# A change to a kernel

A Trainium2 kernel in raw Bass. Each change is traced through the code before it is run; then its result is given, and at the end why.

## The inputs

From the reference program:

~~~python
kernel_name = 'mk_vit_tower_cls_d1_tok_img256_59db6a'
~~~

The reference program's inputs, by name, type and shape:

~~~text
x: float32 [16, 3, 384, 384]
cls_tok: float32 [1, 1, 256]
L0_tok_conv_w: float32 [256, 3, 16, 16]
L0_tok_conv_b: float32 [256]
L0_tok_ln_w: float32 [256]
L0_tok_ln_b: float32 [256]
L0_tok_qkv_w: float32 [768, 256]
L0_tok_qkv_b: float32 [768]
L0_tok_proj_w: float32 [256, 256]
L0_tok_proj_b: float32 [256]
L0_tok_ff_w1: float32 [1024, 256]
L0_tok_ff_b1: float32 [1024]
L0_tok_ff_w2: float32 [256, 1024]
L0_tok_ff_b2: float32 [256]
L0_attn_W0: float32 [512, 256]
L0_attn_b0: float32 [512]
L0_attn_W1: float32 [512, 256]
L0_attn_b1: float32 [512]
L0_ffn_router_w1: float32 [256, 128]
L0_ffn_router_b1: float32 [128]
L0_ffn_router_w2: float32 [128, 6]
L0_ffn_router_b2: float32 [6]
L0_ffn_expert_w1: float32 [6, 256, 256]
L0_ffn_expert_b1: float32 [6, 256]
L0_ffn_expert_w2: float32 [6, 256, 256]
L0_ffn_expert_b2: float32 [6, 256]
L0_ffn_expert_w3: float32 [6, 256, 256]
L0_ffn_expert_b3: float32 [6, 256]
~~~

## The kernel

This version passes the check below. Parts that the changes do not touch are left out, as marked.

~~~python
from contextlib import ExitStack
import numpy as np
import concourse.bass as bass
from concourse import mybir
ALU = mybir.AluOpType
ACT = mybir.ActivationFunctionType
AX_X = mybir.AxisListType.X
F32 = mybir.dt.float32
F16 = mybir.dt.float16
U32 = mybir.dt.uint32
P = 128
IMAGES, CHANNELS, SIDE, PATCH = 16, 3, 384, 16
D = 256
M = D // P
PATCHES = (SIDE // PATCH) ** 2
TOKENS = IMAGES * PATCHES
SEQ = PATCHES + 1
KP = CHANNELS * PATCH * PATCH // P
HF = 1024
MH = HF // P
HEADS, WINDOW = 8, 64
HD = D // HEADS
EXPERTS = 6
ROUTER = D // 2
N = 384
CH = 2
STEPS = TOKENS // (N * CH)
PAIRS = N // (2 * WINDOW)
WINDOWS = N // WINDOW
VALUES = 2
VROWS = WINDOWS // VALUES * 4
POSITIONS = 3
assert (N * POSITIONS) % PATCHES == 0
HALF = [SEQ - SEQ // 2, SEQ // 2]
START = [0, HALF[0]]
TILES = 3
TILE = [HALF[0] // TILES + 1, HALF[1] // TILES]
TSTEP = HALF[1] // TILES
WS = 64.0
INV = 1.0 / WS
EPS = 1e-5
def _columns(sizes):
    at, out = 0, {}
    for name, size in sizes:
        out[name] = at
        at += size
    return out, at
WA, WA_COLS = _columns([("conv", KP * D), ("ff1", M * HF), ("ff2", MH * D), ("qkv", M * 3 * D), ("proj", M * D)])
WB, WB_COLS = _columns([("gru0", M * 2 * D), ("gru1", M * 2 * D), ("router1", M * ROUTER),
                        ("expert1", EXPERTS * M * D), ("expert2", EXPERTS * M * D), ("expert3", EXPERTS * M * D)])
BC, BC_COLS = _columns([("conv", M), ("ln_w", M), ("ln_b", M), ("ff1", MH), ("ff2", M), ("qkv", 3 * M), ("proj", M),
                        ("gru0", 2 * M), ("gru1", 2 * M), ("router1", 1), ("expert1", EXPERTS * M),
                        ("expert2", EXPERTS * M), ("router2", EXPERTS), ("router2_w", EXPERTS), ("cls", M)])
WA_PARTS = [(0, KP * D), (WA["ff1"], M * HF), (WA["ff2"], MH * D), (WA["qkv"], M * 3 * D), (WA["proj"], M * D)]
WB_PART = WB_COLS // 15
GROUPS = {"patches": 1, "conv": M, "mean": 1, "var": 1, "up0": MH, "up1": MH, "down0": M, "down1": M,
          "query_key": 2 * M, "value": VALUES, "score": PAIRS, "turn": PAIRS, "mix": PAIRS, "proj": M}
def entry(stage, c, lo=0, hi=None, ahead=0):
    return stage, c, lo, GROUPS[stage] if hi is None else hi, ahead
TOKENIZER = [
    entry("up0", 1, 0, 2), entry("down0", 0), entry("up0", 1, 2, 4), entry("query_key", 0), entry("up0", 1, 4, 6),
    entry("value", 0), entry("score", 0), entry("up0", 1, 6, 8), entry("down0", 1, 0, 1), entry("turn", 0),
    entry("down0", 1, 1, 2), entry("mix", 0), entry("patches", 0, ahead=1),
    entry("query_key", 1), entry("value", 1), entry("proj", 0), entry("score", 1), entry("up1", 0, 0, 4),
    entry("turn", 1), entry("up1", 0, 4, 8), entry("mix", 1), entry("down1", 0), entry("proj", 1),
    entry("patches", 1, ahead=1),
    entry("conv", 0, ahead=1), entry("mean", 0, ahead=1), entry("up1", 1, 0, 3), entry("var", 0, ahead=1),
    entry("up1", 1, 3, 8),
    entry("up0", 0, 0, 2, 1), entry("down1", 1), entry("up0", 0, 2, 5, 1),
    entry("conv", 1, ahead=1), entry("mean", 1, ahead=1), entry("up0", 0, 5, 7, 1), entry("var", 1, ahead=1),
    entry("up0", 0, 7, 8, 1),
]
GROUPS.update({"mean1": 1, "var1": 1, "gru0": 2 * M, "gru1": 2 * M, "mixed": 0, "mean2": 1, "var2": 1, "router1": 1,
               "router2": 1, "weights": 1, "share": EXPERTS})
LAG2, LAG3 = 1, 3
def expert_steps():
    for n in range(EXPERTS + LAG3):
        if n < EXPERTS:
            yield 1, n
        if 0 <= n - LAG2 < EXPERTS:
            yield 2, n - LAG2
        if 0 <= n - LAG3 < EXPERTS:
            yield 3, n - LAG3
# ... lines 84 to 96 left out
LAYER = layer_phase(0, 0) + layer_phase(1, 1)
def parts_of(body):
    return {"first": [e for e in body if e[4]], "body": body, "last": [e for e in body if not e[4]]}
def rotate(body, places, repeats, start=None, has=lambda stage, n: True):
    filled = dict(start or {p: 0 for p in places})
    plans = {}
# ... lines 103 to 107 left out
    for part, seq in sequences.items():
# ... lines 109 to 112 left out
            if k >= len(places):
                before = seq[k - len(places)]
            elif part == "first":
                before = None
            else:
                before = ends[p][:3] + (ends[p][3] - 1,)
            plan[s, c, n] = (p, filled[p] + k // len(places), uses[p] if part == "body" else 0, before)
        plans[part] = plan
        for p in places:
            filled[p] += uses[p] * (repeats - 1 if part == "body" else 1)
    return plans, filled
TOKENIZER_SIGNALS = {
    "raw_hi": 1, "raw_lo": 1, "conv_out": M, "mean_out": 1, "squared": 1, "var_out": 1, "inverse": 1, "normed": 1,
    "affine": M, "residual": 1, "x0_hi": 1, "x0_lo": 1, "up0_out": MH, "up0_hi": MH, "up0_lo": MH, "down0_out": M,
    "down0_hi": M, "down0_lo": M, "query_key_out": 2 * M, "q_hi": M, "q_lo": M, "k_lo": M, "v_hi": VALUES,
    "value_out": VALUES, "score_top": PAIRS, "score_out": PAIRS, "prob_exp": PAIRS, "prob_sum": PAIRS,
    "prob_rec": PAIRS, "prob_out": PAIRS, "turn_hi": PAIRS, "turn_out": PAIRS, "mix_out": PAIRS, "mix_hi": PAIRS,
    "mix_lo": PAIRS, "proj_out": M, "attended": M, "x1_hi": M, "x1_lo": M, "up1_out": MH, "up1_hi": MH,
    "up1_lo": MH, "down1_out": M, "tokens_out": M,
}
FULL_USERS = {"query_key": "k_lo", "up0": "up0_lo", "up1": "up1_lo", "down0": "down0_lo", "mix": "mix_lo",
              "proj": "attended", "down1": "tokens_out"}
RING = 2
def full_signal(stage, n):
    if stage == "query_key":
        return ("q_lo", n) if n < M else ("k_lo", n - M)
    return FULL_USERS[stage], n
ROUTE_STEPS = 19
LAYER_SIGNALS = {
# ... lines 142 to 151 left out
def build_program(nc, patches, pos, wa, wb, cols, b3, ident, out, images=IMAGES):
    steps = images * PATCHES // (N * CH)
    tok = nc.dram_tensor("tokens_dram", (P, M, TOKENS), F32, kind="Internal").ap()
    with ExitStack() as whole:
        def sb(ctx, name, shape, dt=F32):
            return ctx.enter_context(nc.sbuf_tensor(name, shape, dt))
        def sem(name):
            return whole.enter_context(nc.semaphore(name))
# ... lines 160 to 163 left out
        col = sb(whole, "col", [P, BC_COLS])
        ncol = sb(whole, "ncol", [P, BC_COLS])
        epsc = sb(whole, "epsc", [P, 1])
        scale = sb(whole, "scale", [P, 1])
        ones = sb(whole, "ones", [P, P])
# ... lines 169 to 175 left out
        bank = [whole.enter_context(nc.psum_tensor("bank%d" % b, [P, 512], F32)) for b in range(8)]
        consts_loaded, consts_made = sem("consts_loaded"), sem("consts_made")
        wa_loaded = [sem("wa_loaded%d" % n) for n in range(len(WA_PARTS))]
# ... lines 179 to 184 left out
        S = {n: sem(n) for n in TOKENIZER_SIGNALS}
        half_loaded = [sem("half_loaded%d" % c) for c in range(CH)]
        out_stored = [sem("out_stored%d" % c) for c in range(CH)]
        L = {n: sem(n) for n in LAYER_SIGNALS}
        def count(signals, name, t, n=0):
            return signals[name] * (t + CH) + n + 1
        def weight(block, base, k, width, a, b):
            return block[:, base + k * width + a:base + k * width + b]
        def bias(table, name, m, a=0, b=P):
            return table[a:b, BC[name] + m:BC[name] + m + 1]
        def product(pe, o, terms):
            for k, ((wh, wl), (xh, xl)) in enumerate(terms):
                pe.matmul(o, wh, xh, start=(k == 0), stop=False)
                pe.matmul(o, wh, xl, start=False, stop=False)
                mm = pe.matmul(o, wl, xh, start=False, stop=(k == len(terms) - 1))
            return mm
        plan_a, filled = rotate(TOKENIZER, list(range(8)), steps, has=lambda stage, n: stage != "patches")
        plan_b, _ = rotate(LAYER, list(range(6)), images, filled, has=lambda stage, n: stage != "expert3")
        plan_full, full_uses = rotate(TOKENIZER, list(range(RING)), steps, has=lambda stage, n: stage in FULL_USERS)
        def run_parts(eng, repeats, part, settle=None):
            part(-1, "first")
            if settle is not None:
                settle()
            with eng.Fori(0, repeats - 1) as i:
                part(i, "body")
            part(repeats - 1, "last")
        with ExitStack() as ctx:
            raw = sb(ctx, "raw", [P, CH, KP * N])
            table = sb(ctx, "table", [P, CH, M * N])
            pat_h = sb(ctx, "pat_h", [P, CH, KP * N], F16)
            pat_l = sb(ctx, "pat_l", [P, CH, KP * N], F16)
            z = sb(ctx, "z", [P, CH, M, N])
            res = sb(ctx, "res", [P, CH, M, N])
            vexp_h = sb(ctx, "vexp_h", [P, CH, WINDOWS * 4, 2 * HD], F16)
            vexp_l = sb(ctx, "vexp_l", [P, CH, WINDOWS * 4, 2 * HD], F16)
            kexp_h = sb(ctx, "kexp_h", [P, M, WINDOWS, 4, WINDOW], F16)
            kexp_l = sb(ctx, "kexp_l", [P, M, WINDOWS, 4, WINDOW], F16)
            with ExitStack() as first:
                wraw = sb(first, "wraw", [P, 2, M * HF])
                block = first.enter_context(nc.Block())
                @block.sync
                def _(sp):
                    sp.dma_start(wraw[:, 0, 0:WA_PARTS[0][1]], wa[:, 0:WA_PARTS[0][1]]).then_inc(wa_loaded[0], 16)
                    for c in range(CH):
                        sp.dma_start(raw[:, c, :], patches[c]).then_inc(raw_loaded[c], 16)
                        sp.dma_start(table[:, c, :], pos[c]).then_inc(table_loaded[c], 16)
                    for src, dst in ((cols, col[:, :]), (ident, idf[:, :]), (b3, b3raw[:, :])):
                        sp.dma_start(dst, src).then_inc(consts_loaded, 16)
                    for n, (a, size) in enumerate(WA_PARTS):
                        if n == 0:
                            continue
                        if n >= 2:
                            sp.wait_ge(wa_lo, n - 1)
                        sp.dma_start(wraw[:, n % 2, 0:size], wa[:, a:a + size]).then_inc(wa_loaded[n], 16)
                @block.scalar
                def _(act):
                    for n, (a, size) in enumerate(WA_PARTS):
                        act.wait_ge(wa_loaded[n], 16)
                        act.activation(wah[:, a:a + size], wraw[:, n % 2, 0:size], ACT.Copy, scale=WS).then_inc(wa_hi, 1)
                @block.vector
                def _(dve):
                    for name, per in TOKENIZER_SIGNALS.items():
                        dve.sem_inc(S[name], per * CH)
                    for name, per in LAYER_SIGNALS.items():
                        dve.sem_inc(L[name], per * CH)
                    for c in range(CH):
                        dve.sem_inc(tokens_stored[c], 16)
                        dve.sem_inc(out_stored[c], 16)
                    for n, (a, size) in enumerate(WA_PARTS):
                        dve.wait_ge(wa_hi, n + 1)
                        dve.scalar_tensor_tensor(wal[:, a:a + size], wraw[:, n % 2, 0:size], WS, wah[:, a:a + size],
                                                 ALU.mult, ALU.subtract).then_inc(wa_lo, 1)
                @block.gpsimd
                def _(pool):
                    pool.memset(ones[:, :], 1.0 / D).then_inc(consts_made, 1)
                    pool.memset(epsc[:, :], EPS).then_inc(consts_made, 1)
                    pool.memset(scale[:, :], WS).then_inc(consts_made, 1)
                    for t in (kexp_h, kexp_l, vexp_h, vexp_l):
                        pool.memset(t[:], 0.0).then_inc(consts_made, 1)
                    pool.wait_ge(consts_loaded, 48)
                    pool.tensor_scalar(ncol[:, :], col[:, :], -1.0, None, ALU.mult).then_inc(consts_made, 1)
                    pool.tensor_copy(idh[:, :], idf[:, :]).then_inc(consts_made, 1)
                    pool.tensor_copy(sel[:, :], b3raw[:, D:D + EXPERTS * P]).then_inc(consts_made, 1)
                    pool.tensor_scalar(b3raw[:, 0:D], b3raw[:, 0:D], WS, None, ALU.mult).then_inc(consts_made, 1)
                    pool.wait_ge(consts_made, 11)
                    pool.tensor_copy(b3h[:, :], b3raw[:, 0:D]).then_inc(consts_made, 1)
                    pool.wait_ge(consts_made, 12)
                    pool.tensor_tensor(b3l[:, :], b3raw[:, 0:D], b3h[:, :], ALU.subtract).then_inc(consts_made, 1)
            with ExitStack() as second:
                hid_h = sb(second, "hid_h", [P, CH, MH, N], F16)
                hid_l = sb(second, "hid_l", [P, CH, MH, N], F16)
                x_h = sb(second, "x_h", [P, CH, M, N], F16)
                x_l = sb(second, "x_l", [P, CH, M, N], F16)
# ... lines 278 to 287 left out
                def at(name, t, n=0):
                    return count(TOKENIZER_SIGNALS, name, t, n)
                def product_of(eng, i, part, key):
                    b, k, step, _ = plan_a[part][key]
                    eng.wait_ge(bank_full[b], i * step + k + 1)
                    return bank[b]
                @block.sync
                def _(sp):
                    with sp.Fori(0, steps - 1) as i:
                        for c in range(CH):
                            sp.wait_ge(S["raw_lo"], at("raw_lo", CH * i + c))
                            sp.dma_start(raw[:, c, :], patches[bass.ds(CH * i + CH + c, 1)].rearrange("a p n -> (a p) n")
                                         ).then_inc(raw_loaded[c], 16)
                        for c in range(CH):
                            sp.wait_ge(S["residual"], at("residual", CH * i + c))
                            sp.dma_start(table[:, c, :], pos[bass.ds(CH * i + CH + c, 1)].rearrange("a p n -> (a p) n")
                                         ).then_inc(table_loaded[c], 16)
                        for c in range(CH):
                            sp.wait_ge(S["tokens_out"], at("tokens_out", CH * i + c, M - 1))
                            sp.dma_start(tok[:, :, bass.ds((CH * i + c) * N, N)], z[:, c, :, :]).then_inc(tokens_stored[c], 16)
                    for c in range(CH):
                        sp.wait_ge(S["tokens_out"], at("tokens_out", CH * (steps - 1) + c, M - 1))
                        sp.dma_start(tok[:, :, (CH * (steps - 1) + c) * N:(CH * steps - CH + c + 1) * N], z[:, c, :, :]
                                     ).then_inc(tokens_stored[c], 16)
                    for c in range(CH):
                        sp.wait_ge(tokens_stored[c], 16 * steps + 16)
                @block.gpsimd
                def _(pool):
                    with pool.Fori(0, WB_COLS // WB_PART) as n:
                        cut = bass.ds(n * WB_PART, WB_PART)
                        pool.dma_start(wbraw[:, :], wb[:, cut]).then_inc(wb_loaded, 16)
                        pool.wait_ge(wb_loaded, 16 * n + 16)
                        pool.tensor_tensor(wbraw[:, :], wbraw[:, :], scale[:, 0:1].broadcast_to([P, WB_PART]),
                                           ALU.mult).then_inc(wb_scaled, 1)
                        pool.wait_ge(wb_scaled, n + 1)
                        pool.tensor_copy(wbh[:, cut], wbraw[:, :]).then_inc(wb_hi, 1)
                        pool.wait_ge(wb_hi, n + 1)
                        pool.tensor_tensor(wbl[:, cut], wbraw[:, :], wbh[:, cut], ALU.subtract).then_inc(wb_lo, 1)
                        pool.wait_ge(wb_lo, n + 1)
                @block.tensor
                def _(pe):
                    def stages(i, part):
                        def group(key, ready=None):
                            b, _, _, before = plan_a[part][key]
                            s = None if before is None else before[0]
                            if ready is not None:
                                pe.wait_ge(S[ready[0]], at(*ready))
                            if s is not None and (ready is None or ready[0] != s + "_out"):
                                pe.wait_ge(S[s + "_out"], at(s + "_out", CH * (i + before[3]) + before[1], before[2]))
                            return bank[b], bank_full[b]
                        def linear(stage, c, lo, hi, ready, name, ktiles, width, xh, xl):
                            for m in range(lo, hi):
                                o, filled = group((stage, c, m), ready if m == lo else None)
                                product(pe, o[:, 0:N], [
                                    ([weight(w, WA[name], k, width, m * P, m * P + P) for w in (wah, wal)], (xh(k), xl(k)))
                                    for k in range(ktiles)]).then_inc(filled, 1)
                        for stage, c, lo, hi, ahead in parts_of(TOKENIZER)[part]:
                            t = CH * (i + ahead) + c
                            xs = (lambda k, c=c: x_h[:, c, k, :]), (lambda k, c=c: x_l[:, c, k, :])
                            if stage == "conv":
                                linear(stage, c, lo, hi, ("raw_lo", t), "conv", KP, D, lambda k: pat_h[:, c, k * N:(k + 1) * N],
                                       lambda k: pat_l[:, c, k * N:(k + 1) * N])
                            elif stage in ("mean", "var"):
                                src, ready = (z, ("conv_out", t, M - 1)) if stage == "mean" else (res, ("squared", t))
                                o, filled = group((stage, c, 0), ready)
                                for m in range(M):
                                    mm = pe.matmul(o[:, 0:N], ones[:, :], src[:, c, m, :], start=(m == 0), stop=(m == M - 1))
                                mm.then_inc(filled, 1)
                            elif stage in ("up0", "up1"):
                                ready = ("x0_lo", t) if stage == "up0" else ("x1_lo", t, M - 1)
                                linear(stage, c, lo, hi, ready, "ff1", M, HF, *xs)
                            elif stage in ("down0", "down1"):
                                ready = ("up0_lo" if stage == "down0" else "up1_lo", t, MH - 1)
                                linear(stage, c, lo, hi, ready, "ff2", MH, D, lambda k: hid_h[:, c, k, :], lambda k: hid_l[:, c, k, :])
                            elif stage == "query_key":
                                linear(stage, c, lo, hi, ("down0_lo", t, M - 1), "qkv", M, 3 * D, *xs)
                            elif stage == "value":
                                for n in range(lo, hi):
                                    o, filled = group((stage, c, n))
                                    for w in range(WINDOWS // VALUES):
                                        a = (n * (WINDOWS // VALUES) + w) * WINDOW
                                        for r in range(2):
                                            mm = product(pe, o[r * 64:r * 64 + 64, w * P:w * P + P], [
# ... lines 371 to 373 left out
                                                for k in range(M)])
                                    mm.then_inc(filled, 1)
                            elif stage == "score":
                                pe.wait_ge(S["q_lo"], at("q_lo", t, M - 1))
                                pe.wait_ge(S["k_lo"], at("k_lo", t, M - 1))
                                for p in range(lo, hi):
                                    o, filled = group((stage, c, p))
                                    for w in range(2):
                                        a = (2 * p + w) * WINDOW
                                        for f in range(M):
                                            mm = product(pe, o[w * WINDOW:(w + 1) * WINDOW, f * 256:(f + 1) * 256], [
                                                ([x[:, c, f, a:a + WINDOW] for x in (q_h, q_l)],
                                                 [x[:, f, 2 * p + w, :, :].rearrange("p a b -> p (a b)") for x in (kexp_h, kexp_l)])])
                                    mm.then_inc(filled, 1)
                            elif stage == "turn":
                                for p in range(lo, hi):
                                    o, filled = group((stage, c, p), ("prob_out", t, p))
                                    for h in range(4):
                                        mm = pe.transpose(o[:, h * P:(h + 1) * P],
                                                          prob[:, c, p, 2 * h:2 * h + 2, :].rearrange("p a b -> p (a b)"), idf[:, :])
                                    mm.then_inc(filled, 1)
                            elif stage == "mix":
                                for p in range(lo, hi):
                                    o, filled = group((stage, c, p), ("turn_out", t, p))
                                    for h in range(4):
                                        for w in range(2):
                                            r = (h % 2) * 2 * HD
                                            a = (h // 2) * P + w * WINDOW
                                            mm = product(pe, o[r:r + 2 * HD, a:a + WINDOW], [
                                                ([x[:, c, (2 * p + w) * 4 + h, :] for x in (vexp_h, vexp_l)],
                                                 [x[:, p, h, w * WINDOW:(w + 1) * WINDOW] for x in (pt_h, pt_l)])])
                                    mm.then_inc(filled, 1)
                            elif stage == "proj":
                                linear(stage, c, lo, hi, ("mix_lo", t, PAIRS - 1), "proj", M, D, *xs)
                    def settle():
                        pe.wait_ge(S["up0_out"], at("up0_out", 0, MH - 1))
                        pe.wait_ge(S["var_out"], at("var_out", 1))
                    run_parts(pe, steps, stages, settle)
                @block.scalar
                def _(act):
                    act.wait_ge(consts_made, 13)
                    def stages(i, part):
                        def keep(key):
                            r, _, _, before = plan_full[part][key]
                            if before is not None:
                                name, n = full_signal(before[0], before[2])
                                act.wait_ge(S[name], at(name, CH * (i + before[3]) + before[1], n))
                            return full[:, r, :]
                        for stage, c, lo, hi, ahead in parts_of(TOKENIZER)[part]:
                            t = CH * (i + ahead) + c
                            if stage == "conv":
                                act.wait_ge(tokens_stored[c], 16 * (i + ahead) + 16)
                                for m in range(lo, hi):
                                    o = product_of(act, i, part, (stage, c, m))
                                    act.activation(z[:, c, m, :], o[:, 0:N], ACT.Identity, bias=bias(col, "conv", m),
                                                   scale=INV).then_inc(S["conv_out"], 1)
                            elif stage == "patches":
                                act.wait_ge(raw_loaded[c], 16 * (i + ahead) + 16)
                                act.activation(pat_h[:, c, :], raw[:, c, :], ACT.Copy).then_inc(S["raw_hi"], 1)
                            elif stage == "mean":
                                act.wait_ge(S["mean_out"], at("mean_out", t))
                                act.activation(res[:, c, :, :], z[:, c, :, :], ACT.Square).then_inc(S["squared"], 1)
                            elif stage == "var":
                                o = product_of(act, i, part, (stage, c, 0))
                                act.activation(std[:, c, :], o[:, 0:N], ACT.Sqrt, bias=epsc[:, 0:1]).then_inc(S["var_out"], 1)
                                act.wait_ge(S["normed"], at("normed", t))
                                for m in range(M):
                                    act.activation(res[:, c, m, :], z[:, c, m, :], ACT.Identity, bias=bias(col, "ln_b", m),
                                                   scale=bias(col, "ln_w", m)).then_inc(S["affine"], 1)
                            elif stage in ("up0", "up1"):
                                for m in range(lo, hi):
                                    f = keep((stage, c, m))
                                    o = product_of(act, i, part, (stage, c, m))
                                    act.activation(f, o[:, 0:N], ACT.Gelu_apprx_tanh, bias=bias(col, "ff1", m),
# ... lines 448 to 484 left out
                            elif stage == "mix":
                                for p in range(lo, hi):
# ... lines 487 to 491 left out
                                    a.then_inc(S["mix_out"], 1)
                    run_parts(act, steps, stages, lambda: act.wait_ge(S["up0_lo"], at("up0_lo", 0, MH - 1)))
                @block.vector
                def _(dve):
                    def stages(i, part):
                        def kept(key):
                            return full[:, plan_full[part][key][0], :]
                        def split(src, hi, lo, hi_name, lo_name, t, n=0):
                            dve.tensor_copy(hi, src).then_inc(S[hi_name], 1)
                            dve.wait_ge(S[hi_name], at(hi_name, t, n))
                            dve.tensor_tensor(lo, src, hi, ALU.subtract).then_inc(S[lo_name], 1)
                        for stage, c, lo, hi, ahead in parts_of(TOKENIZER)[part]:
                            t = CH * (i + ahead) + c
                            zc, rc = (x[:, c, :, :] for x in (z, res))
                            if stage == "patches":
                                dve.wait_ge(S["raw_hi"], at("raw_hi", t))
                                dve.tensor_tensor(pat_l[:, c, :], raw[:, c, :], pat_h[:, c, :], ALU.subtract).then_inc(S["raw_lo"], 1)
                            elif stage == "mean":
                                o = product_of(dve, i, part, (stage, c, 0))
                                dve.tensor_tensor(zc, zc, o[:, 0:N].unsqueeze(1).broadcast_to([P, M, N]),
                                                  ALU.subtract).then_inc(S["mean_out"], 1)
                            elif stage == "var":
                                dve.wait_ge(S["var_out"], at("var_out", t))
                                dve.reciprocal(std[:, c, :], std[:, c, :]).then_inc(S["inverse"], 1)
                                dve.wait_ge(S["inverse"], at("inverse", t))
                                dve.tensor_tensor(zc, zc, std[:, c, :].unsqueeze(1).broadcast_to([P, M, N]),
                                                  ALU.mult).then_inc(S["normed"], 1)
                                dve.wait_ge(S["affine"], at("affine", t, M - 1))
                                dve.wait_ge(table_loaded[c], 16 * (i + ahead) + 16)
                                dve.tensor_tensor(rc.rearrange("p m n -> p (m n)"), rc.rearrange("p m n -> p (m n)"),
                                                  table[:, c, :], ALU.add).then_inc(S["residual"], 1)
                                dve.wait_ge(S["residual"], at("residual", t))
                                split(rc, x_h[:, c, :, :], x_l[:, c, :, :], "x0_hi", "x0_lo", t)
# ... lines 525 to 555 left out
                            elif stage == "score":
                                for p in range(lo, hi):
                                    o = product_of(dve, i, part, (stage, c, p)).rearrange("p (h k) -> p h k", h=HEADS)
                                    dve.tensor_reduce(top[:, c, p, :], o, AX_X, ALU.max).then_inc(S["score_top"], 1)
                                    dve.wait_ge(S["score_top"], at("score_top", t, p))
                                    dve.tensor_tensor(prob[:, c, p, :, :], o, top[:, c, p, :].unsqueeze(2).broadcast_to([P, HEADS, WINDOW]),
                                                      ALU.subtract).then_inc(S["score_out"], 1)
                                for p in range(lo, hi):
                                    pr, rr = prob[:, c, p, :, :], rec[:, c, p, :]
                                    dve.wait_ge(S["prob_exp"], at("prob_exp", t, p))
                                    dve.tensor_reduce(rr, pr, AX_X, ALU.add).then_inc(S["prob_sum"], 1)
                                    dve.wait_ge(S["prob_sum"], at("prob_sum", t, p))
                                    dve.reciprocal(rr, rr).then_inc(S["prob_rec"], 1)
                                    dve.wait_ge(S["prob_rec"], at("prob_rec", t, p))
                                    dve.scalar_tensor_tensor(pr, pr, WS, rr.unsqueeze(2).broadcast_to([P, HEADS, WINDOW]),
                                                             ALU.mult, ALU.mult).then_inc(S["prob_out"], 1)
                            elif stage == "turn":
                                for p in range(lo, hi):
                                    dve.wait_ge(S["turn_hi"], at("turn_hi", t, p))
                                    b = plan_a[part][stage, c, p][0]
                                    hi, lo = (x[:, p, :, :].rearrange("p a b -> p (a b)") for x in (pt_h, pt_l))
                                    dve.tensor_tensor(lo, bank[b][:, :], hi, ALU.subtract).then_inc(S["turn_out"], 1)
                            elif stage == "mix":
                                for p in range(lo, hi):
# ... lines 580 to 582 left out
                            elif stage == "proj":
                                for m in range(lo, hi):
                                    dve.wait_ge(S["proj_out"], at("proj_out", t, m))
                                    dve.tensor_tensor(res[:, c, m, :], kept((stage, c, m)), res[:, c, m, :], ALU.add).then_inc(S["attended"], 1)
                                    dve.wait_ge(S["attended"], at("attended", t, m))
                                    if m == 0:
                                        product_of(dve, i, part, (stage, c, M - 1))
                                    split(res[:, c, m, :], x_h[:, c, m, :], x_l[:, c, m, :], "x1_hi", "x1_lo", t, m)
                            elif stage == "down1":
                                for m in range(lo, hi):
                                    dve.wait_ge(S["down1_out"], at("down1_out", t, m))
                                    dve.tensor_tensor(z[:, c, m, :], kept((stage, c, m)), res[:, c, m, :], ALU.add).then_inc(S["tokens_out"], 1)
                    run_parts(dve, steps, stages)
        with ExitStack() as ctx:
# ... lines 597 to 635 left out
            def at(name, t, n=0):
                return count(LAYER_SIGNALS, name, t, n)
            def product_of(eng, i, part, key):
                b, k, step, _ = plan_b[part][key]
                eng.wait_ge(bank_full[b], i * step + k + 1)
                return bank[b]
            def cut(c):
                return slice(START[c], START[c] + HALF[c])
            @block.sync
            def _(sp):
                first = [1, START[1]]
                size = [HALF[0] - 1, HALF[1]]
                for c in range(CH):
                    a = first[c]
                    sp.dma_start(hin[:, :, a:a + size[c]], tok[:, :, a - 1:a - 1 + size[c]]).then_inc(half_loaded[c], 16)
                def store(i, c):
                    sp.wait_ge(L["combined"], at("combined", CH * i + c, M - 1))
                    sp.dma_start(out[:, :, bass.ds(i * SEQ + START[c], HALF[c])], ob[:, :, cut(c)]).then_inc(out_stored[c], 16)
                def load(i, c):
                    sp.wait_ge(L["mixed"], at("mixed", CH * i + c))
                    a = first[c]
                    sp.dma_start(hin[:, :, a:a + size[c]], tok[:, :, bass.ds((i + 1) * PATCHES + a - 1, size[c])]
                                 ).then_inc(half_loaded[c], 16)
                with sp.Fori(0, images - 1) as i:
                    for c in range(CH):
                        load(i, c)
                    for c in range(CH):
                        store(i, c)
                for c in range(CH):
                    store(images - 1, c)
                for c in range(CH):
                    sp.wait_ge(out_stored[c], 16 * images + 16)
            @block.gpsimd
            def _(pool):
                pool.memset(chance[:], -1.0).then_inc(layer_consts, 1)
                for e in range(EXPERTS):
                    pool.memset(number[:, :, e:e + 1], float(e)).then_inc(layer_consts, 1)
            @block.tensor
            def _(pe):
                pe.wait_ge(layer_consts, 2 + EXPERTS)
                def stages(i, part):
                    def group(key, ready=None):
                        b, _, _, before = plan_b[part][key]
                        s = None if before is None else before[0]
                        if ready is not None:
                            pe.wait_ge(L[ready[0]], at(*ready))
                        if s is not None and (ready is None or ready[0] != s + "_out"):
                            pe.wait_ge(L[s + "_out"], at(s + "_out", CH * (i + before[3]) + before[1], before[2]))
                        return bank[b], bank_full[b]
                    for stage, c, lo, hi, ahead in parts_of(LAYER)[part]:
                        t = CH * (i + ahead) + c
                        w = HALF[c]
                        if stage[:-1] in ("mean", "var"):
                            if stage == "mean1":
                                pe.wait_ge(half_loaded[c], 16 * (i + ahead) + 16)
                                ready = None
                            else:
# ... lines 693 to 695 left out
                            for m in range(M):
                                mm = pe.matmul(o[:, 0:w], ones[:, :], src[:, m, cut(c)], start=(m == 0), stop=(m == M - 1))
                            mm.then_inc(filled, 1)
                        elif stage in ("gru0", "gru1"):
                            name = "norm1_lo" if stage == "gru0" else "state0_lo"
# ... lines 701 to 712 left out
                        elif stage == "router2":
                            o, filled = group(("router2", c, 0), ("router1_out", t))
                            for j in range(TILES):
                                a = START[c] + j * TSTEP
                                mm = pe.matmul(o[0:TILE[c], j * EXPERTS:(j + 1) * EXPERTS], rh[:, a:a + TILE[c]],
                                               col[:, BC["router2_w"]:BC["router2_w"] + EXPERTS], start=True, stop=True)
                            mm.then_inc(filled, 1)
                        elif stage == "weights":
                            o, filled = group(("weights", c, 0), ("route", t, ROUTE_STEPS - 1))
                            for j in range(TILES):
                                a = j * TSTEP
                                mm = pe.transpose(o[0:2 * EXPERTS, :].bitcast(F16)[:, a:a + TILE[c]],
                                                  parts[0:TILE[c], c, j, :], idh[0:TILE[c], 0:TILE[c]])
                            mm.then_inc(filled, 1)
                        elif stage == "share":
                            for e in range(EXPERTS):
                                o, filled = group((stage, c, e), ("weights_out", t) if e == 0 else None)
                                pe.matmul(o[:, 0:w], sel[:, e * P:e * P + P], wt[:, cut(c)], start=True, stop=True).then_inc(filled, 1)
                        elif stage[:-1] == "expert":
                            layer, e = int(stage[-1]), lo // M
# ... lines 733 to 743 left out
                            for m in range(M):
# ... lines 745 to 754 left out
                                if e == EXPERTS - 1:
                                    pe.matmul(sums[m][:, 0:w], b3h[:, m * P:m * P + P], wt[:, cut(c)], start=False, stop=False)
                                    pe.matmul(sums[m][:, 0:w], b3l[:, m * P:m * P + P], wt[:, cut(c)],
                                              start=False, stop=True).then_inc(L["sums_full"], 1)
                def settle():
                    pe.wait_ge(L["share_out"], at("share_out", 0, EXPERTS - 1))
                    pe.wait_ge(L["gru1_out"], at("gru1_out", 1, 2 * M - 1))
                run_parts(pe, images, stages, settle)
            @block.scalar
            def _(act):
                def stages(i, part):
                    for stage, c, lo, hi, ahead in parts_of(LAYER)[part]:
                        t = CH * (i + ahead) + c
                        w = HALF[c]
                        if stage[:-1] == "mean":
                            k = stage[-1]
                            act.wait_ge(L[stage + "_out"], at(stage + "_out", t))
                            act.activation(sq[:, :, cut(c)], z[:, :, cut(c)], ACT.Square).then_inc(L["squared" + k], 1)
                        elif stage[:-1] == "var":
                            o = product_of(act, i, part, (stage, c, 0))
                            act.activation(std[:, cut(c)], o[:, 0:w], ACT.Sqrt, bias=epsc[:, 0:1]).then_inc(L[stage + "_out"], 1)
                        elif stage in ("gru0", "gru1"):
                            for n in range(lo, hi):
                                o, m, f = product_of(act, i, part, (stage, c, n)), n // 2, (n % 2) * M + n // 2
                                if n % 2 == 0:
                                    act.activation(forget[:, m, cut(c)], o[:, 0:w], ACT.Sigmoid, bias=bias(ncol, stage, f), scale=-INV)
                                    act.activation(take[:, m, cut(c)], o[:, 0:w], ACT.Sigmoid, bias=bias(col, stage, f),
                                                   scale=INV).then_inc(L[stage + "_out"], 1)
                                else:
                                    act.activation(soft[:, m, cut(c)], o[:, 0:w], ACT.Sigmoid, bias=bias(col, stage, f), scale=INV)
                                    act.activation(cand[:, m, cut(c)], o[:, 0:w], ACT.Relu, bias=bias(col, stage, f),
                                                   scale=INV).then_inc(L[stage + "_out"], 1)
                        elif stage == "router1":
                            o = product_of(act, i, part, ("router1", c, 0))
                            act.activation(rh[:, cut(c)], o[:, 0:w], ACT.Relu, bias=bias(col, "router1", 0),
                                           scale=INV).then_inc(L["router1_out"], 1)
                        elif stage == "router2":
                            lg = logit[0:TILE[c], c, :, :].rearrange("p a b -> p (a b)")
                            act.wait_ge(L["route"], at("route", t, 1))
                            act.activation(lg, lg, ACT.Exp).then_inc(L["router_exp"], 1)
                            act.wait_ge(L["route"], at("route", t, 8))
                            act.activation(gap[0:TILE[c], c, :], gap[0:TILE[c], c, :], ACT.Exp).then_inc(L["router_exp2"], 1)
                        elif stage == "share":
                            for e in range(EXPERTS):
                                o = product_of(act, i, part, (stage, c, e))
                                act.activation(share[:, e, cut(c)], o[:, 0:w], ACT.Copy).then_inc(L["share_out"], 1)
                        elif stage in ("expert1", "expert2"):
                            used, ring = ("h1_lo", full1) if stage == "expert1" else ("h2_lo", full2)
                            for n in range(lo, hi):
                                act.wait_ge(L[used], at(used, t, n - 2))
                                o = product_of(act, i, part, (stage, c, n))
                                act.activation(ring[:, n % M, 0:w], o[:, 0:w], ACT.Relu, bias=bias(col, stage, n),
                                               scale=INV).then_inc(L[stage + "_out"], 1)
                run_parts(act, images, stages)
            @block.vector
            def _(dve):
                dve.tensor_copy(hin[:, :, 0:1], col[:, BC["cls"]:BC["cls"] + M].unsqueeze(2)).then_inc(layer_consts, 1)
                dve.wait_ge(layer_consts, 2 + EXPERTS)
                def stages(i, part):
                    def split(src, hi, lo, hi_name, lo_name, t, n=0):
                        dve.tensor_copy(hi, src).then_inc(L[hi_name], 1)
                        dve.wait_ge(L[hi_name], at(hi_name, t, n))
                        dve.tensor_tensor(lo, src, hi, ALU.subtract).then_inc(L[lo_name], 1)
                    for stage, c, lo, hi, ahead in parts_of(LAYER)[part]:
                        t = CH * (i + ahead) + c
# ... lines 820 to 862 left out
                            def step(d):
                                d.then_inc(L["route"], 1)
                                dve.wait_ge(L["route"], at("route", t, done[0]))
                                done[0] += 1
                            def wide(x):
                                return x.unsqueeze(2).broadcast_to([q, TILES, EXPERTS])
# ... lines 869 to 929 left out
def _by_input(w):
    k, n = w.shape
    return w.reshape(k // P, P, n).transpose(1, 0, 2).reshape(P, -1)
def _positions():
    place = np.arange(PATCHES, dtype=np.float32)[:, None]
    i = np.arange(0, D, 2, dtype=np.float32)
    angle = place * np.exp(-np.log(np.float32(10000.0)) * i / np.float32(D)).astype(np.float32)
    pe = np.stack([np.sin(angle), np.cos(angle)], axis=-1).reshape(PATCHES, D).astype(np.float32)
    every = np.tile(pe, (IMAGES, 1))
    return np.ascontiguousarray(every.reshape(TOKENS // N, N, M, P).transpose(0, 3, 2, 1).reshape(TOKENS // N, P, M * N))
def kernel(x, cls_tok, **w):
# ... lines 941 to 944 left out
    patches = np.asarray(x).reshape(IMAGES, CHANNELS, side, PATCH, side, PATCH).transpose(1, 3, 5, 0, 2, 4)
    patches = patches.reshape(KP, P, TOKENS // N, N).transpose(2, 1, 0, 3).reshape(TOKENS // N, P, KP * N)
# ... lines 947 to 950 left out
    def tall(v):
        return v.reshape(-1, P).T
    rows = [tall(g["tok_" + n]) for n in ("conv_b", "ln_w", "ln_b", "ff_b1", "ff_b2", "qkv_b", "proj_b")]
    rows += [tall(g[n]) for n in ("attn_b0", "attn_b1", "ffn_router_b1", "ffn_expert_b1", "ffn_expert_b2")]
    rows += [np.tile(g["ffn_router_b2"], (P, 1)), g["ffn_router_w2"],
# ... lines 956 to 967 left out
    args = [nc.dram_tensor(k, a.shape, mybir.dt.from_np(a.dtype), kind="ExternalInput").ap() for k, a in arrays.items()]
    args.append(nc.dram_tensor("out", (P, M, IMAGES * SEQ), F32, kind="ExternalOutput").ap())
# ... lines 970 to 973 left out
~~~

## The check

Each version is built for the chip and then run in the instruction-level simulator with its race detector on. The run must end, and the outputs must be finite and agree with the reference within bounds. A version can fail by a data race, a semaphore race, a deadlock, NaN or inf, wrong values, a read of memory that it has not written, or a refusal by the build. The simulator fills memory that was never written with NaN and refuses most reads of bytes that still belong to an earlier tile.

## Change 1, to the kernel above

~~~diff
--- before.py
+++ after.py
@@ -53,7 +53,7 @@
                         ("expert2", EXPERTS * M), ("router2", EXPERTS), ("router2_w", EXPERTS), ("cls", M)])
 WA_PARTS = [(0, KP * D), (WA["ff1"], M * HF), (WA["ff2"], MH * D), (WA["qkv"], M * 3 * D), (WA["proj"], M * D)]
 WB_PART = WB_COLS // 15
-GROUPS = {"patches": 1, "conv": M, "mean": 1, "var": 1, "up0": MH, "up1": MH, "down0": M, "down1": M,
+GROUPS = {"patches": 1, "conv": M, "var": 1, "up0": MH, "up1": MH, "down0": M, "down1": M,
           "query_key": 2 * M, "value": VALUES, "score": PAIRS, "turn": PAIRS, "mix": PAIRS, "proj": M}
 def entry(stage, c, lo=0, hi=None, ahead=0):
     return stage, c, lo, GROUPS[stage] if hi is None else hi, ahead
@@ -64,10 +64,10 @@
     entry("query_key", 1), entry("value", 1), entry("proj", 0), entry("score", 1), entry("up1", 0, 0, 4),
     entry("turn", 1), entry("up1", 0, 4, 8), entry("mix", 1), entry("down1", 0), entry("proj", 1),
     entry("patches", 1, ahead=1),
-    entry("conv", 0, ahead=1), entry("mean", 0, ahead=1), entry("up1", 1, 0, 3), entry("var", 0, ahead=1),
+    entry("conv", 0, ahead=1), entry("up1", 1, 0, 3), entry("var", 0, ahead=1),
     entry("up1", 1, 3, 8),
     entry("up0", 0, 0, 2, 1), entry("down1", 1), entry("up0", 0, 2, 5, 1),
-    entry("conv", 1, ahead=1), entry("mean", 1, ahead=1), entry("up0", 0, 5, 7, 1), entry("var", 1, ahead=1),
+    entry("conv", 1, ahead=1), entry("up0", 0, 5, 7, 1), entry("var", 1, ahead=1),
     entry("up0", 0, 7, 8, 1),
 ]
 GROUPS.update({"mean1": 1, "var1": 1, "gru0": 2 * M, "gru1": 2 * M, "mixed": 0, "mean2": 1, "var2": 1, "router1": 1,
@@ -122,7 +122,7 @@
             filled[p] += uses[p] * (repeats - 1 if part == "body" else 1)
     return plans, filled
 TOKENIZER_SIGNALS = {
-    "raw_hi": 1, "raw_lo": 1, "conv_out": M, "mean_out": 1, "squared": 1, "var_out": 1, "inverse": 1, "normed": 1,
+    "raw_hi": 1, "raw_lo": 1, "conv_out": M, "squared": 1, "var_out": 1, "inverse": 1, "normed": 1,
     "affine": M, "residual": 1, "x0_hi": 1, "x0_lo": 1, "up0_out": MH, "up0_hi": MH, "up0_lo": MH, "down0_out": M,
     "down0_hi": M, "down0_lo": M, "query_key_out": 2 * M, "q_hi": M, "q_lo": M, "k_lo": M, "v_hi": VALUES,
     "value_out": VALUES, "score_top": PAIRS, "score_out": PAIRS, "prob_exp": PAIRS, "prob_sum": PAIRS,
@@ -221,6 +221,8 @@
             kexp_l = sb(ctx, "kexp_l", [P, M, WINDOWS, 4, WINDOW], F16)
             with ExitStack() as first:
                 wraw = sb(first, "wraw", [P, 2, M * HF])
+                wmean = sb(first, "wmean", [P, KP])
+                centered, bias_mean, bias_centered = sem("centered"), sem("bias_mean"), sem("bias_centered")
                 block = first.enter_context(nc.Block())
                 @block.sync
                 def _(sp):
@@ -236,10 +238,19 @@
                         if n >= 2:
                             sp.wait_ge(wa_lo, n - 1)
                         sp.dma_start(wraw[:, n % 2, 0:size], wa[:, a:a + size]).then_inc(wa_loaded[n], 16)
+                @block.tensor
+                def _(pe):
+                    pe.wait_ge(consts_made, 1)
+                    pe.wait_ge(consts_loaded, 48)
+                    pe.matmul(bank[0][:, 0:M], ones[:, :], col[:, BC["conv"]:BC["conv"] + M], start=True, stop=True
+                              ).then_inc(bias_mean, 1)
                 @block.scalar
                 def _(act):
                     for n, (a, size) in enumerate(WA_PARTS):
-                        act.wait_ge(wa_loaded[n], 16)
+                        if n == 0:
+                            act.wait_ge(centered, 2)
+                        else:
+                            act.wait_ge(wa_loaded[n], 16)
                         act.activation(wah[:, a:a + size], wraw[:, n % 2, 0:size], ACT.Copy, scale=WS).then_inc(wa_hi, 1)
                 @block.vector
                 def _(dve):
@@ -250,6 +261,19 @@
                     for c in range(CH):
                         dve.sem_inc(tokens_stored[c], 16)
                         dve.sem_inc(out_stored[c], 16)
+                    conv_w = wraw[:, 0, 0:KP * D].rearrange("p (k o) -> p k o", o=D)
+                    dve.wait_ge(wa_loaded[0], 16)
+                    dve.tensor_reduce(wmean[:, :], conv_w, AX_X, ALU.add).then_inc(centered, 1)
+                    dve.wait_ge(centered, 1)
+                    dve.scalar_tensor_tensor(conv_w, wmean[:, :].unsqueeze(2).broadcast_to([P, KP, D]), -1.0 / D, conv_w,
+                                             ALU.mult, ALU.add).then_inc(centered, 1)
+                    conv_b = col[:, BC["conv"]:BC["conv"] + M]
+                    for m in range(M):
+                        if m == 0:
+                            dve.wait_ge(bias_mean, 1)
+                        else:
+                            dve.wait_ge(bias_centered, m)
+                        dve.tensor_scalar(conv_b, conv_b, bank[0][:, m:m + 1], None, ALU.subtract).then_inc(bias_centered, 1)
                     for n, (a, size) in enumerate(WA_PARTS):
                         dve.wait_ge(wa_hi, n + 1)
                         dve.scalar_tensor_tensor(wal[:, a:a + size], wraw[:, n % 2, 0:size], WS, wah[:, a:a + size],
@@ -262,7 +286,8 @@
                     for t in (kexp_h, kexp_l, vexp_h, vexp_l):
                         pool.memset(t[:], 0.0).then_inc(consts_made, 1)
                     pool.wait_ge(consts_loaded, 48)
-                    pool.tensor_scalar(ncol[:, :], col[:, :], -1.0, None, ALU.mult).then_inc(consts_made, 1)
+                    gates = slice(BC["gru0"], BC["gru1"] + 2 * M)
+                    pool.tensor_scalar(ncol[:, gates], col[:, gates], -1.0, None, ALU.mult).then_inc(consts_made, 1)
                     pool.tensor_copy(idh[:, :], idf[:, :]).then_inc(consts_made, 1)
                     pool.tensor_copy(sel[:, :], b3raw[:, D:D + EXPERTS * P]).then_inc(consts_made, 1)
                     pool.tensor_scalar(b3raw[:, 0:D], b3raw[:, 0:D], WS, None, ALU.mult).then_inc(consts_made, 1)
@@ -347,11 +372,10 @@
                             if stage == "conv":
                                 linear(stage, c, lo, hi, ("raw_lo", t), "conv", KP, D, lambda k: pat_h[:, c, k * N:(k + 1) * N],
                                        lambda k: pat_l[:, c, k * N:(k + 1) * N])
-                            elif stage in ("mean", "var"):
-                                src, ready = (z, ("conv_out", t, M - 1)) if stage == "mean" else (res, ("squared", t))
-                                o, filled = group((stage, c, 0), ready)
+                            elif stage == "var":
+                                o, filled = group((stage, c, 0), ("squared", t))
                                 for m in range(M):
-                                    mm = pe.matmul(o[:, 0:N], ones[:, :], src[:, c, m, :], start=(m == 0), stop=(m == M - 1))
+                                    mm = pe.matmul(o[:, 0:N], ones[:, :], res[:, c, m, :], start=(m == 0), stop=(m == M - 1))
                                 mm.then_inc(filled, 1)
                             elif stage in ("up0", "up1"):
                                 ready = ("x0_lo", t) if stage == "up0" else ("x1_lo", t, M - 1)
@@ -430,8 +454,7 @@
                             elif stage == "patches":
                                 act.wait_ge(raw_loaded[c], 16 * (i + ahead) + 16)
                                 act.activation(pat_h[:, c, :], raw[:, c, :], ACT.Copy).then_inc(S["raw_hi"], 1)
-                            elif stage == "mean":
-                                act.wait_ge(S["mean_out"], at("mean_out", t))
+                                act.wait_ge(S["conv_out"], at("conv_out", t, M - 1))
                                 act.activation(res[:, c, :, :], z[:, c, :, :], ACT.Square).then_inc(S["squared"], 1)
                             elif stage == "var":
                                 o = product_of(act, i, part, (stage, c, 0))
@@ -506,10 +529,6 @@
                             if stage == "patches":
                                 dve.wait_ge(S["raw_hi"], at("raw_hi", t))
                                 dve.tensor_tensor(pat_l[:, c, :], raw[:, c, :], pat_h[:, c, :], ALU.subtract).then_inc(S["raw_lo"], 1)
-                            elif stage == "mean":
-                                o = product_of(dve, i, part, (stage, c, 0))
-                                dve.tensor_tensor(zc, zc, o[:, 0:N].unsqueeze(1).broadcast_to([P, M, N]),
-                                                  ALU.subtract).then_inc(S["mean_out"], 1)
                             elif stage == "var":
                                 dve.wait_ge(S["var_out"], at("var_out", t))
                                 dve.reciprocal(std[:, c, :], std[:, c, :]).then_inc(S["inverse"], 1)
~~~

### Trace

1. The hunks, in order.
 - GROUPS loses `"mean": 1`.
 - TOKENIZER loses `entry("mean", 0, ahead=1)` and `entry("mean", 1, ahead=1)`, so plan_a rotates over one bank use fewer per chunk.
 - TOKENIZER_SIGNALS loses `mean_out`.
 - First block: new SBUF `wmean` [P, KP], new semaphores `centered`, `bias_mean`, `bias_centered`.
 - New tensor program: a matmul of `ones` by the two conv bias columns into `bank[0][:, 0:M]`.
 - Scalar: the n = 0 wait becomes `centered` >= 2.
 - Vector: row sums of `wraw` slot 0, in-place centring, then two subtractions in `col`.
 - Pool: `ncol` is made for the gate columns only.
 - PE tokenizer: the mean/var branch becomes var only, reading `res`.
 - ACT tokenizer: the line `elif stage == "mean":` and its `mean_out` wait go; a `conv_out` wait comes in.
 - DVE tokenizer: the mean branch goes.

2. Names. `mean_out` leaves the signal table. In the printed tokenizer code its users were the ACT wait and the DVE increment, and both are removed. `group` forms `s + "_out"` from the earlier user of a bank; "mean" is no longer in the sequence, so that name is not formed. The layer has its own `mean1` and `mean2` with table L. Parts of `rotate` are left out, but it is fed from TOKENIZER and GROUPS, which agree with each other. `zc` is still used in var.

3. Weight centring. KP = 3*16*16/128 = 6, so `conv_w` is [128, 6, 256] over 1536 of the 2048 columns of slot 0. DVE waits `wa_loaded[0]` >= 16, sums over o into `wmean` [128, 6] and increments `centered` to 1. It waits for 1, then computes wmean * (-1/256) + conv_w and brings `centered` to 2. Can ACT read `wraw` slot 0 too early? `act.wait_ge(centered, 2)` closes it. The load for n = 2 into slot 0 waits `wa_lo` >= 1, which follows the DVE's own read after `wa_hi` >= 1. The in-place write reads and writes the same elements through the same pattern, so no shifted overlap arises. The wait on `centered` covers the same-engine read after write of `wmean`, which the Trainium skill (VectorE page) says the drain alone does not cover.

4. Bias centring. The PE waits `consts_made` >= 1. The first Pool increment belongs to `ones`. Could the `epsc` memset meet it instead? Every Q7 core takes the instructions in turn, and an instruction completes only when all eight cores are done, so the second cannot complete before the first. `consts_loaded` >= 48 needs all three loads complete. The matmul writes `bank[0]` columns 0 and 1: the sum over partitions of bias column m, divided by 256. Is it right that both results are subtracted from both columns? The mean over 256 channels is the sum of the two results, so `conv_b` minus column 0 minus column 1 is correct. The m = 1 subtraction waits `bias_centered` >= 1. Its scalar operand is a [P, 1] pointer in PSUM, with one SBUF tensor input, which VectorE may read. All partitions start at 0.

5. `col` has two accessors in this block after loading: DVE writes the conv columns 0 and 1, and Pool reads the gate columns, now `slice(BC["gru0"], BC["gru1"] + 2 * M)`. These are disjoint. Does something read the unwritten part of `ncol`? The printed reader is `bias(ncol, stage, f)` in gru0 and gru1, with f at most 3, inside the slice. Pool's increments before 11 are unchanged: 3 + 4 + 4.

6. PE var branch: the matmuls read `res` after `("squared", t)`, so everything depends on where ACT now makes `squared`. Old mean work needed `conv_out`; the new square needs it directly.

7. ACT branch order after the change. The chain starts with `if stage == "conv":`, which issues the M activations that increment `S["conv_out"]`. Then comes `elif stage == "patches":` with the `raw_loaded` wait and the `pat_h` copy. The removed line is the `elif stage == "mean":` header. Is the new wait then in the conv branch or in patches? In the hunk it follows `act.activation(pat_h[:, c, :], raw[:, c, :], ACT.Copy)` with the same indent and no header between, so it is the tail of patches:
 `act.wait_ge(S["conv_out"], at("conv_out", t, M - 1))`
 followed by the Square into `res`.

8. First trip by hand. `run_parts` calls `part(-1, "first")`, whose entries are those with ahead = 1 in list order: patches 0, patches 1, conv 0, up1 entries absent, var 0, and so on. At patches 0: i = -1, ahead = 1, c = 0, t = 0. ACT waits `raw_loaded[0]` >= 16, which is satisfied by the first block, copies into `pat_h`, then waits `conv_out` >= count(…, 0, 1) = 2*(0 + 2) + 1 + 1 = 6. The semaphore was seeded with `per * CH` = 2*2 = 4.

9. Who could raise it from 4 to 6? The printed increment of `conv_out` is `.then_inc(S["conv_out"], 1)` on ACT's own conv branch, two entries later in the same ACT program. The wait stands in front of it on the same in-order queue. Might the omitted ACT lines 448 to 484 supply it? They lie in the stage chain from up0 on, all behind patches 0 in this part, so ACT cannot reach them either. The DVE program's visible signals for conv are none, and the old protocol has ACT alone evacuating conv.

10. The other engines. The `raw_hi` increment does fire, so DVE makes `pat_l` for chunk 0 and increments `raw_lo` to 3, then waits for `raw_hi` of chunk 1, which ACT never issues. PE runs conv 0 for both m and fills two banks, then waits for `squared` at count 1*(0 + 2) + 0 + 1 = 3 against a seed of 2. Sync waits on the `raw_lo` count 3, which is met, so it may load `raw` for the next t, then waits for chunk 1's `raw_lo`. Pool finishes its weight loop. Nothing left can increment `conv_out`.

11. A middle or last trip is never reached. Had it been, the same shape would repeat: patches precedes its own conv in the body list.

12. Weighing. The first block closes at every point traced. The misplaced tail of the patches branch makes ACT wait on an increment that ACT issues later, on every schedule, at the first tokenizer entry of ACT. No race or illegal operand was found before that point, and no output is written, so a hang should be what is met first.

Verdict before the run: it deadlocks (chance of passing: 2 in 100).

### Result

The version deadlocked.

~~~text
DeadlockException: Deadlock detected!
simulate(): machine quiescent with 46 timeline(s) still parked — deadlock:
  core 0 I-2524: parked on SemWait { wait: SyncWait { sync_type: semaphore, id: 129, ant_name: Some("conv_out"), wait_mode: sem_ge_imm, wait_value: Some(6), wait_reg: None }, receive_overhead_ns: 8 }
  core 0 I-3182: parked on SemWait { wait: SyncWait { sync_type: semaphore, id: 127, ant_name: Some("raw_hi"), wait_mode: sem_ge_imm, wait_value: Some(4), wait_reg: None }, receive_overhead_ns: 7 }
  core 0 I-369: parked on SemWait { wait: SyncWait { sync_type: semaphore, id: 130, ant_name: Some("squared"), wait_mode: sem_ge_imm, wait_value: Some(3), wait_reg: None }, receive_overhead_ns: 29 }
[cut]
~~~

## Trying a fix

Steps 7 to 9 found it: `conv_out` at 6 is ACT's own wait in `patches`. `raw_hi` at 4 is DVE on chunk 1, `squared` at 3 is PE; the rest is cut. The wait and Square belong behind the loop in ACT's `conv` branch.

~~~diff
--- before.py
+++ after.py
@@ -452,9 +452,9 @@
                                     act.activation(z[:, c, m, :], o[:, 0:N], ACT.Identity, bias=bias(col, "conv", m),
                                                    scale=INV).then_inc(S["conv_out"], 1)
+                                act.wait_ge(S["conv_out"], at("conv_out", t, M - 1))
+                                act.activation(res[:, c, :, :], z[:, c, :, :], ACT.Square).then_inc(S["squared"], 1)
                             elif stage == "patches":
                                 act.wait_ge(raw_loaded[c], 16 * (i + ahead) + 16)
                                 act.activation(pat_h[:, c, :], raw[:, c, :], ACT.Copy).then_inc(S["raw_hi"], 1)
-                                act.wait_ge(S["conv_out"], at("conv_out", t, M - 1))
-                                act.activation(res[:, c, :, :], z[:, c, :, :], ACT.Square).then_inc(S["squared"], 1)
                             elif stage == "var":
                                 o = product_of(act, i, part, (stage, c, 0))
~~~

Both `conv_out` increments now precede the wait, and `squared` still rises once per chunk. The `tokens_stored` wait at the head of `conv` orders the last `down1` read of `res` before the Square. Bank uses per body fall from 82 to 80, so the rotation shifts, but `rotate` recomputes the waits and `settle` still covers the first part. The remaining risk is a race or rounding fault that the hang hid in the later trips. Chance of passing: 90 in 100.

The patched version passed the check.

The run confirms that the misplaced lines were the only fault the check meets; the version was not run on a chip. The patch cures the hang and adds no order beyond what the Square needs, since it reads `z` as the conv branch leaves it. Nothing of the change is given up, and no other printed branch shows the same slip. The centring hunks passed only together with it. That `rotate` recomputes the bank waits rests partly on its left-out lines; the pass bears it out in the simulator.

## Why change 1 failed

An engine takes its program in order, so a wait in front of its own only increments can never be met. The Trainium skill's page on hangs names unsatisfiable semaphore waits as a cause, so a chip would hang too. Before the change, `elif stage == "mean":` kept the Square out of the patches branch, and TOKENIZER listed each mean entry behind its conv entry.

The trace in hindsight. Steps 7 to 9 decided it, and they hold against the printed code.

Step 5 is false at "`col` has two accessors in this block after loading": the new PE matmul reads the conv columns too. That read is ordered before the DVE write by `bias_mean`, so no race follows. Step 11 is false for a last trip: part "last" keeps only the entries without ahead, so it has no patches entry, and the shape would repeat only in the body.

Step 10 is loose at "for the next t": the load that Sync may issue is for t = 2, chunk 0 of the next trip. Step 9 touches the left-out ACT lines only to say that they cannot be reached, which the order of the entries supports.

The patched version keeps the centring and bias hunks of steps 3 to 5 and passes, which bears out their conclusions in the simulator.

To carry over. When a branch header is removed from a stage chain, check which branch its leftover lines join, and whether a semaphore wait among them now precedes, in the order of the entries, work by which this engine makes or enables the increments that the wait counts.
